# A change to a kernel

A Trainium2 kernel in raw Bass. Each change is traced through the code before it is run; then its result is given, and at the end why.

## The inputs

The reference program's inputs, by name, type and shape:

~~~text
x: float32 [32, 256, 256]
ctx_1024: float32 [32, 256, 256]
itok_BxS2_4_31999: int32 [32, 256]
ctxb_2048x64: float32 [32, 256, 64]
L0_xattn_A: float32 [64, 64]
L0_xattn_Bmat: float32 [256, 64]
L0_xattn_Cmat: float32 [64, 256]
L0_xattn_W_in: float32 [256, 256]
L0_xattn_b_in: float32 [256]
L0_xattn_W_qkv: float32 [768, 256]
L0_xattn_b_qkv: float32 [768]
L0_xattn_W_o: float32 [256, 256]
L0_xattn_b_o: float32 [256]
L0_xattn_W_prog: float32 [256, 64]
L0_xattn_b_prog: float32 [256]
L0_xattn_g1: float32 [256]
L0_xattn_beta1: float32 [256]
L0_xattn_g2: float32 [256]
L0_xattn_beta2: float32 [256]
~~~

## The kernel

This version passes the check below. Parts that the changes do not touch are left out, as marked.

~~~python
from contextlib import ExitStack
import concourse.bass as bass
from concourse import mybir
F32 = mybir.dt.float32
F32R = mybir.dt.float32r
ALU = mybir.AluOpType
ACT = mybir.ActivationFunctionType
AX = mybir.AxisListType
P = 128
EPS = 1e-5
def xattn_seq_kernel(nc, x, ctx_in, itok, probs, A, Bmat, Cmat, W_in, b_in, W_qkv, b_qkv, W_o, b_o,
                     W_prog, b_prog, g1, beta1, g2, beta2, out):
    B, T, H = x.shape
    S = A.shape[0]
    PR = probs.shape[2]
    HD = 32
    NH = H // HD
    NG = H // P
    NJ = P // HD
    NC = T // P
    STACK = 7 * 16
    MR = 3 * HD
    SCALE = float(HD) ** -0.5
    TQ = P // B
    BS = 16
    TO = T // 4
    GB = 4
    NK = TO // BS
    assert 2 * S == P and NK * 2 * GB == B and NK % 2 == 0
    stack = ExitStack()
    with stack:
        def sb(name, shape, dt=F32):
            return stack.enter_context(nc.sbuf_tensor(name, shape, dt))
        def sem(name):
            return stack.enter_context(nc.semaphore(name))
        def sem2(name):
            return [sem(f"{name}{i}") for i in range(2)]
        ident = sb("ident", [P, P])
# ... lines 39 to 42 left out
        wT_hi = sb("wT_hi", [P, NG, 3 * H], F32R)
        wT_lo = sb("wT_lo", [P, NG, 3 * H], F32R)
        woT = sb("woT", [P, NG, H])
# ... lines 46 to 48 left out
        vecs = sb("vecs", [P, 5, NG])
        bqk_perm = sb("bqk_perm", [P, 4])
        bv_nat = sb("bv_nat", [P, NG])
        bqk = sb("bqk", [P, 4])
        bv = sb("bv", [P, NG])
        bu = sb("bu", [P, 1])
        bo = sb("bo", [P, H])
        sel_batch = sb("sel_batch", [P, B])
        prob_part = sb("prob_part", [P, PR])
        prob_meanT = sb("prob_meanT", [PR, B])
        mod_rows = sb("mod_rows", [B, H])
        x_in = sb("x_in", [P, 2, NC, H])
# ... lines 61 to 89 left out
        resid = sb("resid", [P, B, NC, H])
        spare = iter(range(3, B))
        def in_resid(rows, a, width):
            return resid[0:rows, next(spare)].rearrange("p c h -> p (c h)")[:, 0:a * width]\
                .rearrange("p (a w) -> p a w", a=a)
        wqkv_nat = resid[:, 0:3].rearrange("p b c h -> p (b c) h")
        wo_nat = in_resid(P, NG, H)
        win_nat = in_resid(P, NG, H)
        bmat = in_resid(P, NG, S)
        a_twice = in_resid(S, 1, P)
        wprog_nat = in_resid(P, NG, PR)
        bo_row = in_resid(P, 1, H)
        bprog_row = in_resid(B, 1, H)
        yu = sb("yu", [P, T, B])
        yu_free = yu[:].rearrange("p t b -> p (t b)")
        prob_in = yu_free[:, 0:T // TQ * PR]
        wT = yu_free[:, 4096:4096 + NG * 3 * H].rearrange("p (k c) -> p k c", k=NG)
        wu_raw = yu_free[:, 6144:6144 + NG * S].rearrange("p (k s) -> p k s", k=NG)
        wprogT = yu_free[0:PR, 7168:7168 + H]
        ring = cn[:].rearrange("p a c h -> p (a c h)").rearrange("p (t b) -> p t b", b=B)
        yu_stage = xn[:, 0].rearrange("p c h -> p (c h)").rearrange("p (b t) -> p b t", t=TO)
        out_tile = [x_in[:].rearrange("p a c h -> p (a c) h"), c_in[:].rearrange("p a c h -> p (a c) h")]
        unit = [stack.enter_context(nc.psum_tensor(f"unit{i}", [P, NJ, T], F32)) for i in range(2)]
        bank = [stack.enter_context(nc.psum_tensor(f"bank{i}", [P, 2, T], F32)) for i in range(4)]
        bank_x, bank_c = bank[0:2]
        bank_o = bank[2:4]
        mod_dram = nc.dram_tensor("mod_scratch", [B, H], F32).ap()
        weights_in = sem("weights_in")
        wqkv_in = sem("wqkv_in")
        probs_in = sem("probs_in")
        mod_out = sem("mod_out")
        consts_pool = sem("consts_pool")
        consts_dve = sem("consts_dve")
        set_t = sem("set_t")
        set_e = sem("set_e")
        xc_in = sem2("xc_in")
        mod_in = sem2("mod_in")
        stats1_done = sem("stats1_done")
        norm1_done = sem("norm1_done")
        resid_pre = sem("resid_pre")
# ... lines 130 to 178 left out
        def wait(eng, s, value):
            if isinstance(value, int) and value <= 0:
                return
            eng.wait_ge(s, value)
        def wait_apart(eng, s, value):
            if isinstance(value, int) and value <= 0:
                return
            eng.wait_ge(s, value)
            if not isinstance(value, int):
                eng.nop(nofuse=True)
        def slots(eng, one_slot, first=-4):
            for s in range(first, 3):
                one_slot(s, s // 2, s % 2)
            with eng.Fori(1, B // 2 - 3) as i:
                one_slot(2 * i + 1, i, 1)
                one_slot(2 * i + 2, i + 1, 0)
            for s in range(B - 5, B + 2):
                one_slot(s, s // 2, s % 2)
        def has(s, lead):
            return not isinstance(s, int) or 0 <= s + lead < B
        block = stack.enter_context(nc.Block())
        @block.sync
        def _(sp):
            loads = [
                (wo_nat, W_o.rearrange("(r p) h -> p r h", p=P)),
                (win_nat, W_in.rearrange("(r p) h -> p r h", p=P)),
                (bmat, Bmat.rearrange("(r p) s -> p r s", p=P)),
                (a_twice[:, 0, 0:S], A), (a_twice[:, 0, S:P], A),
                (wprog_nat, W_prog.rearrange("(r p) s -> p r s", p=P)),
                (c2[0:S, :], Cmat), (c2[S:P, :], Cmat),
                (bo_row[:, 0], b_o.rearrange("(a h) -> a h", a=1).broadcast_to([P, H])),
                (bprog_row[:, 0], b_prog.rearrange("(a h) -> a h", a=1).broadcast_to([B, H])),
                (bv_nat[:], b_qkv[2 * H:3 * H].rearrange("(g p) -> p g", p=P)),
            ]
            for n, v in enumerate((g1, beta1, g2, beta2, b_in)):
                loads.append((vecs[:, n, :], v.rearrange("(g p) -> p g", p=P)))
            perm = b_qkv[0:2 * H].rearrange("(g j d) -> j d g", j=NJ, d=HD)
            for j in range(NJ):
                loads.append((bqk_perm[j:P:NJ, :], perm[j]))
            assert len(loads) == 20
            def load_xc(b, parity):
                wait_apart(sp, norm1_done, b - 1)
                wait_apart(sp, resid_pre, b - 1)
                sp.dma_start(x_in[:, parity], x[b].rearrange("(c p) h -> p c h", p=P)
                             if isinstance(b, int) else
                             x[bass.ds(b, 1)].rearrange("a (c p) h -> p (a c) h", p=P)).then_inc(xc_in[parity], 16)
                sp.dma_start(c_in[:, parity], ctx_in[b].rearrange("(c p) h -> p c h", p=P)
                             if isinstance(b, int) else
                             ctx_in[bass.ds(b, 1)].rearrange("a (c p) h -> p (a c) h", p=P)).then_inc(xc_in[parity], 16)
            sp.dma_start(wqkv_nat, W_qkv.rearrange("(r p) h -> p r h", p=P)).then_inc(wqkv_in, 16)
            load_xc(0, 0)
            load_xc(1, 1)
            sp.dma_start(prob_in, probs.rearrange("b (k t) s -> (b k) (t s)", k=TQ)).then_inc(probs_in, 16)
            for dst, src in loads:
                sp.dma_start(dst, src, allow_slow_non_contiguous=True).then_inc(weights_in, 16)
            def one_slot(s, pair, parity):
                other = 1 - parity
                if has(s, 4):
                    load_xc(s + 4, parity)
                if isinstance(s, int) and s == 0:
                    sp.wait_ge(set_e, 12)
                    sp.dma_start(mod_dram, mod_rows[:]).then_inc(mod_out, 16)
                    sp.wait_ge(mod_out, 16)
                if has(s, -1):
                    wait_apart(sp, resid_done, s - 2)
                    sp.dma_start(mod_b[:, other, :],
                                 (mod_dram[s - 1:s] if isinstance(s, int) else mod_dram[bass.ds(s - 1, 1)])
                                 .broadcast_to([P, H])).then_inc(mod_in[other], 16)
                if has(s, 1):
                    wait_apart(sp, logit_psum, 4 * s)
                    sp.dma_start(q_stack[other][MR:MR + NH].bitcast(F32).rearrange("p j g (n w) -> p (j g n) w", w=P),
                                 zeros[:].unsqueeze(1).broadcast_to([NH, NJ * NG * T // P, P]))\
                        .then_inc(stack_in[other], 16)
                    for n, (ready, dst) in enumerate(((q_split, q_stack), (k_split, k_stack))):
                        wait_apart(sp, ready, s + 2)
                        for r in range(3):
                            lo = r == (1 if n == 0 else 2)
                            src = (qk_lo if lo else qk_hi)[:, n].bitcast(F32).rearrange("p g t -> p (g t)")
                            sp.dma_start(dst[other][HD * r:HD * r + HD].bitcast(F32)
                                         .rearrange("p j g t -> p j (g t)"), src).then_inc(stack_in[other], 16)
            slots(sp, one_slot, first=-2)
            for c in range(T // TO):
                with sp.Fori(0, NK) as k:
                    for g in range(2):
                        wait_apart(sp, out_done[g], NK * c + k + 2)
                        sp.dma_start(out[bass.ds(2 * GB * k + GB * g, GB), TO * c:TO * c + TO].rearrange("b t h -> t b h"),
                                     out_tile[g][TO * (c % 2):TO * (c % 2) + TO]).then_inc(stored[g], 16)
            for g in range(2):
                sp.wait_ge(stored[g], 16 * (B // (2 * GB) * (T // TO) + 1))
        @block.gpsimd
        def _(pool):
            pool.memset(ident[:], 0.0).then_inc(consts_pool, 1)
            pool.memset(sel_batch[:], 1.0 / T).then_inc(consts_pool, 1)
            pool.wait_ge(consts_pool, 2)
            pool.affine_select(out=ident[:], in_=ident[:], compare_op=ALU.not_equal, fill=1.0, base=0,
                               pattern=[[-1, P]], channel_multiplier=1).then_inc(consts_pool, 1)
            pool.affine_select(out=sel_batch[:], in_=sel_batch[:], compare_op=ALU.is_ge, fill=0.0, base=0,
                               pattern=[[-TQ, B]], channel_multiplier=1).then_inc(consts_pool, 1)
            pool.wait_ge(consts_pool, 4)
            pool.affine_select(out=sel_batch[:], in_=sel_batch[:], compare_op=ALU.is_ge, fill=0.0, base=TQ - 1,
                               pattern=[[TQ, B]], channel_multiplier=-1).then_inc(consts_pool, 1)
            pool.wait_ge(consts_pool, 5)
            pool.memset(neg_max[:], 0.0).then_inc(consts_pool, 1)
            pool.memset(zeros[:], 0.0).then_inc(consts_pool, 1)
            pool.wait_ge(consts_pool, 7)
            for n in range(2):
                pool.tensor_copy(k_stack[n][MR:P], ident[MR:P, MR:MR + NH].rearrange("p (g j) -> p j g", j=NJ)
                                 .unsqueeze(3).broadcast_to([P - MR, NJ, NG, T])).then_inc(consts_pool, 1)
            pool.wait_ge(consts_pool, 9)
            pool.wait_ge(consts_dve, 2)
            def one_slot(s, pair, parity):
                other = 1 - parity
                def take_residual():
                    wait(pool, stats1_done, s + 4)
                    for c in range(NC):
                        dst = resid[:, s + 3, c] if isinstance(s, int) else resid[:, bass.ds(s + 3, 1), c]
                        a = x_in[:, other, c]
                        bb = bo[:]
                        if not isinstance(s, int):
                            a = a.unsqueeze(1)
                            bb = bb.unsqueeze(1)
                        last = pool.tensor_tensor(dst, a, bb, ALU.add)
                    last.then_inc(resid_pre, 1)
                if has(s, 1):
                    for n, (ready, split, hi, lo) in enumerate(((xT_done, x_split, xnT_hi, xnT_lo),
                                                                (cT_done, c_split, cnT_hi, cnT_lo))):
                        wait(pool, ready, s + 2)
                        pool.tensor_tensor(lo[:], qk32[:, n], hi[:].bitcast(F32), ALU.subtract)\
                            .then_inc(split, 1)
                    if has(s, 0):
                        wait(pool, stack_in[parity], STACK * (pair + 1))
                    for n, (ready, split) in enumerate(((q_done, q_split), (k_done, k_split))):
                        wait(pool, ready, s + 2)
                        pool.tensor_tensor(qk_lo[:, n], qk32[:, n], qk_hi[:, n].bitcast(F32), ALU.subtract)\
                            .then_inc(split, 1)
                if has(s, 3) and has(s, -1):
                    take_residual()
                if has(s, -1):
                    wait(pool, x1_done, s)
                    wait(pool, mod_in[other], 16 * (pair + parity))
                    for c in range(NC):
                        dst = resid[:, s - 1, c] if isinstance(s, int) else resid[:, bass.ds(s - 1, 1), c]
                        a, bb = x1[:, c], mod_b[:, other]
                        if not isinstance(s, int):
                            a, bb = a.unsqueeze(1), bb.unsqueeze(1)
                        last = pool.tensor_tensor(dst, a, bb, ALU.add)
                    last.then_inc(resid_done, 1)
                if has(s, -1):
# ... lines 327 to 330 left out
                    for c in range(NC):
                        last = pool.tensor_scalar(xn2[:, c], x1[:, c], nmean2[:, c:c + 1], rstd2[:, c:c + 1],
                                                  ALU.add, ALU.mult)
                    last.then_inc(norm2_done, 1)
                if has(s, 3):
                    wait(pool, stats1_done, s + 4)
                    pool.tensor_tensor(rstd1[:, other], rstd1[:, other], minus_half[:], ALU.pow)\
                        .then_inc(pool_pow1, 1)
                    wait(pool, pool_pow1, s + 4)
                    wait(pool, xT_psum, s + 2)
                    wait_apart(pool, cT_psum, s + 2)
                    for n, (src, dst) in enumerate(((x_in, xn), (c_in, cn))):
                        for c in range(NC):
                            m = 2 * n + c
                            last = pool.tensor_scalar(dst[:, other, c], src[:, other, c],
                                                      nmean1[:, other, m:m + 1], rstd1[:, other, m:m + 1],
                                                      ALU.add, ALU.mult)
                    last.then_inc(norm1_done, 1)
                if has(s, 3) and not has(s, -1):
                    wait(pool, set_e, 13)
                    take_residual()
            slots(pool, one_slot)
            def load_u(k, h):
                wait_apart(pool, z_ready, BS * (k - 1) + 1)
                pool.tensor_copy(ring[S:P, BS * h:BS * h + BS, :], yu[S:P, bass.ds(BS * k, BS), :]).then_inc(u_loaded, 1)
            pool.wait_ge(resid_done, B)
            pool.wait_ge(cT_psum, B)
            pool.wait_ge(u_done, B)
            load_u(0, 0)
            load_u(1, 1)
            with pool.Fori(1, T // (2 * BS)) as i:
                for h in range(2):
                    load_u(2 * i + h, h)
        @block.scalar
        def _(act):
            act.wait_ge(set_e, 13)
            def split_in(s, pair, parity, n, ready, used, done):
                wait(act, ready, s + 2)
                wait(act, used, s + 2)
                if has(s, 0):
                    wait(act, stack_in[parity], STACK * (pair + 1))
                for dst in (qk32, qk_hi):
                    for g in range(NG):
                        last = act.activation(dst[:, n, g], bank_x[:, g], ACT.Identity,
                                              bias=bqk[:, 2 * n + g:2 * n + g + 1])
                last.then_inc(done, 1)
            def one_slot(s, pair, parity):
                other = 1 - parity
                if has(s, 1):
                    wait(act, xT_psum, s + 2)
                    wait(act, q_psum, s + 1)
                    wait(act, q_split, s + 1)
                    act.activation(qk32[:, 0], bank_x[:], ACT.Identity)
                    act.activation(xnT_hi[:], bank_x[:], ACT.Identity).then_inc(xT_done, 1)
                if has(s, -2):
                    wait(act, u_psum, s - 1)
                    dst = yu[S:P, :, s - 2:s - 1] if isinstance(s, int) else yu[S:P, :, bass.ds(s - 2, 1)]
                    act.activation(dst, bank_o[0][S:P, 0, :].unsqueeze(2), ACT.Identity,
                                   bias=bu[S:P, :]).then_inc(u_done, 1)
                if has(s, 1):
                    wait(act, cT_psum, s + 2)
                    wait(act, k_psum, s + 1)
                    wait(act, v_psum, s + 1)
                    wait(act, k_split, s + 1)
                    act.activation(qk32[:, 1], bank_c[:], ACT.Identity)
                    act.activation(cnT_hi[:], bank_c[:], ACT.Identity).then_inc(cT_done, 1)
                    split_in(s, pair, parity, 0, q_psum, x_split, q_done)
                if has(s, 0):
                    wait(act, maxT0_psum, s + 1)
                    act.activation(q_stack[parity][MR:MR + NH, :, :, 0:P].rearrange("p j g t -> p (j g) t"),
                                   unit[0][MR:MR + NH, 0:1, 0:P].broadcast_to([NH, NH, P]), ACT.Identity)\
                        .then_inc(maxT0_done, 1)
                if has(s, 1):
                    wait(act, v_psum, s + 2)
                    wait(act, pv_psum, 4 * s)
                    act.activation(v_sb[:, 1 - parity], bank_c[:], ACT.Identity).then_inc(v_done, 1)
                if has(s, 1):
                    split_in(s, pair, parity, 1, k_psum, c_split, k_done)
                if has(s, 0):
                    for n in range(4):
                        g, c = divmod(n, 2)
                        wait(act, logit_psum, 4 * s + n + 1)
                        wait(act, pv_psum, 4 * s + n - 1)
                        act.activation(probs_exp[n % 2][:], unit[n % 2][:], ACT.Exp,
                                       scale=SCALE).then_inc(exp_done, 1)
                if has(s, -1):
                    wait(act, x2T_psum, s)
                    wait(act, u_psum, s - 1)
                    act.activation(xn2T[:], bank_x[:], ACT.Identity).then_inc(x2T_done, 1)
            slots(act, one_slot)
            act.wait_ge(x2T_done, B)
# ... lines 422 to 431 left out
        def _(dve):
            dve.memset(ones_hd[:], 1.0).then_inc(consts_dve, 1)
            dve.memset(minus_half[:], -0.5)
            dve.memset(rsum[:], 0.0).then_inc(consts_dve, 1)
            for g in range(2):
                dve.memset(count_start[:, 2 * g:2 * g + 1], 0.0).then_inc(out_done[g], 1)
                dve.memset(count_start[:, 2 * g + 1:2 * g + 2], 0.0).then_inc(stored[g], 16)
            dve.memset(count_start[:, 4:5], 0.0).then_inc(ring_free, 2)
            dve.wait_ge(consts_dve, 2)
            for n in range(2):
                dve.tensor_copy(q_stack[n][MR:P].rearrange("p j g t -> p j (g t)"),
                                rsum[MR:P].rearrange("p g t -> p (g t)").unsqueeze(1)
                                .broadcast_to([P - MR, NJ, NG * T])).then_inc(consts_dve, 1)
            def statistics(b, pair, parity):
                wait(dve, xc_in[parity], 32 * (pair + 1))
                wait(dve, stats1_done, b)
                wait(dve, norm1_done, b - 1)
                for n, src in enumerate((x_in, c_in)):
                    for c in range(NC):
                        last = dve.bn_stats(stat1[:, 2 * n + c], src[:, parity, c])
                last.then_inc(dve_stat1, 1)
                wait_apart(dve, dve_stat1, b + 1)
                for m in range(4):
                    last = dve.bn_aggr(mv1[:, parity, m], stat1[:, m])
                last.then_inc(dve_mv1, 1)
                wait(dve, dve_mv1, b + 1)
                dve.tensor_scalar(nmean1[:, parity], mv1[:, parity, :, 0], -1.0, None, ALU.mult)
                dve.tensor_scalar(rstd1[:, parity], mv1[:, parity, :, 1], EPS, None, ALU.add)\
                    .then_inc(stats1_done, 1)
            statistics(0, 0, 0)
            for r in range(6):
                dve.wait_ge(set_t, r // 2 + 1)
                src = (unit[0], unit[1], bank_x)[r // 2]
                flat = (src[:].rearrange("p a b -> p (a b)"))[:, 256 * (r % 2):256 * (r % 2) + 256]
                flat = flat.rearrange("p (k c) -> p k c", k=NG)
                dst = wT[:, :, P * r:P * r + P]
                if r < 4:
                    for k in range(NG):
                        ins = dve.tensor_copy(dst[:, k].rearrange("p (d j) -> p d j", j=NJ),
                                              flat[:, k].rearrange("p (j d) -> p d j", j=NJ))
                else:
                    ins = dve.tensor_copy(dst, flat)
                ins.then_inc(set_e, 1)
            dve.wait_ge(probs_in, 16)
            dve.tensor_reduce(prob_part[:], prob_in.rearrange("p (t s) -> p s t", s=PR), AX.X, ALU.add)\
                .then_inc(consts_dve, 1)
            dve.wait_ge(weights_in, 16 * 20)
            statistics(1, 0, 1)
            dve.wait_ge(set_t, 4)
            for r in range(NG):
                ins = dve.tensor_copy(woT[:, :, P * r:P * r + P],
                                      bank_c[:, r].rearrange("p (k c) -> p k c", k=NG))
            ins.then_inc(set_e, 1)
            dve.wait_ge(set_t, 5)
            dve.tensor_copy(wprogT, bank[2][0:PR, 0, :])
            dve.tensor_copy(aT2[:], bank[2][:, 1, 0:S])
            dve.tensor_copy(wu_raw, bank[3][:, 0, 0:NG * S].rearrange("p (k s) -> p k s", k=NG))
            dve.tensor_copy(prob_meanT[:], bank[3][0:PR, 1, 0:B]).then_inc(set_e, 1)
            dve.wait_ge(set_t, 6)
            dve.tensor_tensor(bqk[:], bank_x[:, 0, 0:4], bqk_perm[:], ALU.add).then_inc(set_e, 1)
            dve.tensor_tensor(bv[:], bank_x[:, 0, 4:6], bv_nat[:], ALU.add).then_inc(set_e, 1)
            dve.tensor_copy(bu[S:P, :], bank_x[S:P, 0, 8:9]).then_inc(set_e, 1)
            dve.wait_ge(set_t, 7)
            dve.tensor_tensor(mod_rows[:], bank[2][0:B, 0, :], bprog_row[:, 0], ALU.add).then_inc(set_e, 1)
            dve.wait_ge(set_t, 8)
            dve.tensor_tensor(bo[:], bank_c[:, 0], bo_row[:, 0], ALU.add).then_inc(set_e, 1)
            for k in range(NG):
                dve.tensor_scalar(wT[:, k], wT[:, k], vecs[:, 0, k:k + 1], None, ALU.mult)
                ins = dve.tensor_scalar(wu[:, k], wu_raw[:, k], vecs[:, 2, k:k + 1], None, ALU.mult)
            ins.then_inc(set_e, 1)
            dve.wait_ge(set_e, 14)
            dve.tensor_copy(wT_hi[:], wT).then_inc(set_e, 1)
            dve.wait_ge(set_e, 15)
            dve.tensor_tensor(wT_lo[:], wT, wT_hi[:].bitcast(F32), ALU.subtract).then_inc(set_e, 1)
            def one_slot(s, pair, parity):
                other = 1 - parity
                def normalise(b, g):
                    wait(dve, pv_psum, 4 * b + 2 * g + 2)
                    if g == 0:
                        wait(dve, y_psum, b)
                    dve.reciprocal(rsum[:, g], bank_o[g][:, 1]).then_inc(rsum_done, 1)
                    wait(dve, rsum_done, 2 * b + g + 1)
                    dve.tensor_tensor(oT[:, g], bank_o[g][:, 0], rsum[:, g], ALU.mult).then_inc(oT_done, 1)
                if has(s, 0):
                    for n in range(4):
                        g, c = divmod(n, 2)
                        wait(dve, score_psum, 4 * s + n + 1)
                        if n == 0:
                            wait(dve, maxT1_psum, s)
                        dve.tensor_reduce(neg_max[:, c, MR + NJ * g:MR + NJ * g + NJ], unit[n % 2][:], AX.X, ALU.max,
                                          negate=True).then_inc(max_done, 1)
                    wait(dve, maxT1_psum, s + 1)
                    dve.tensor_copy(q_stack[parity][MR:MR + NH, :, :, P:T].rearrange("p j g t -> p (j g) t"),
                                    unit[1][MR:MR + NH, 0:1, P:T].broadcast_to([NH, NH, P])).then_inc(maxT1_done, 1)
                if has(s, 4):
                    statistics(s + 4, pair + 2, parity)
                if has(s, -1):
                    wait(dve, y_psum, s)
                    wait(dve, resid_done, s - 1)
                    wait(dve, norm2_done, s - 1)
                    wait(dve, resid_pre, s)
                    if isinstance(s, int):
                        dve.tensor_tensor(x1[:], bank_c[:], resid[:, s - 1], ALU.add).then_inc(x1_done, 1)
                    else:
                        dve.tensor_tensor(x1[:].unsqueeze(1), bank_c[:].unsqueeze(1), resid[:, bass.ds(s - 1, 1)], ALU.add)\
                            .then_inc(x1_done, 1)
                    wait(dve, x1_done, s)
                    for c in range(NC):
                        last = dve.bn_stats(stat2[:, c], x1[:, c])
                    last.then_inc(dve_stat2, 1)
                    wait_apart(dve, dve_stat2, s)
                    for c in range(NC):
                        last = dve.bn_aggr(mv2[:, c], stat2[:, c])
                    last.then_inc(dve_mv2, 1)
                    wait(dve, norm2_done, s - 1)
                    wait_apart(dve, dve_mv2, s)
                    dve.tensor_scalar(nmean2[:], mv2[:, :, 0], -1.0, None, ALU.mult)
                    dve.tensor_scalar(rstd2[:], mv2[:, :, 1], EPS, None, ALU.add).then_inc(stats2_done, 1)
                if has(s, 0):
                    normalise(s, 0)
                    normalise(s, 1)
            slots(dve, one_slot, first=-2)
            def write_back(k, h):
                wait(dve, y_ready, BS * k + BS + 1)
                dve.tensor_copy(yu[0:S, bass.ds(BS * k, BS), :], ring[0:S, BS * h:BS * h + BS, :]).then_inc(ring_free, 1)
            def outputs(c, k):
                q = NK * c + k
                dve.wait_ge(ring_free, NK * (c + 1) + 2)
                dve.tensor_copy(yu_stage, yu[:, TO * c:TO * c + TO, bass.ds(2 * GB * k, 2 * GB)]
                                .rearrange("p t b -> p b t")).then_inc(stage_done, 1)
                rows = slice(TO * (c % 2), TO * (c % 2) + TO)
                for g in range(2):
                    wait_apart(dve, stored[g], 16 * q + 16)
                    wait_apart(dve, out_psum, 2 * q + g + 1)
                    dve.tensor_tensor(out_tile[g][rows], unit[g][rows],
                                      resid[rows, bass.ds(2 * GB * k + GB * g, GB), c // 2], ALU.add)\
                        .then_inc(out_done[g], 1)
# ... lines 569 to 584 left out
        def _(pe):
            pe.wait_ge(consts_pool, 3)
            pe.wait_ge(wqkv_in, 16)
            for r in range(6):
                dst = (unit[0], unit[1], bank_x)[r // 2][:].rearrange("p a b -> p (a b)")
                for k in range(NG):
                    c = 256 * (r % 2) + P * k
                    last = pe.transpose(dst[:, c:c + P], wqkv_nat[:, r, P * k:P * k + P], ident[:])
                if r % 2:
                    last.then_inc(set_t, 1)
            pe.wait_ge(weights_in, 16 * 20)
            for r in range(NG):
                for k in range(NG):
                    last = pe.transpose(bank_c[:, r, P * k:P * k + P], wo_nat[:, r, P * k:P * k + P], ident[:])
            last.then_inc(set_t, 1)
            for r in range(NG):
                pe.transpose(bank[2][0:PR, 0, P * r:P * r + P], wprog_nat[:, r], ident[:])
            pe.transpose(bank[2][:, 1, 0:S], a_twice[:, 0], ident[0:S, 0:S])
            for k in range(NG):
                for m in range(NG):
                    pe.matmul(bank[3][:, 0, S * k:S * k + S], win_nat[:, m, P * k:P * k + P], bmat[:, m],
                              start=(m == 0), stop=(m == NG - 1))
            pe.wait_ge(consts_dve, 5)
            pe.wait_ge(consts_pool, 5)
            pe.matmul(bank[3][0:PR, 1, 0:B], prob_part[:], sel_batch[:], start=True, stop=True).then_inc(set_t, 1)
            pe.wait_ge(set_e, 8)
            for r in range(6):
                for k in range(NG):
                    pe.matmul(bank_x[:, 0, r:r + 1], wT[:, k, P * r:P * r + P], vecs[:, 1, k:k + 1],
                              start=(k == 0), stop=(k == NG - 1))
            for k in range(NG):
                pe.matmul(bank_x[S:P, 0, 8:9], wu_raw[:, k], vecs[:, 3, k:k + 1], start=(k == 0), stop=False)
            for m in range(NG):
                last = pe.matmul(bank_x[S:P, 0, 8:9], bmat[:, m], vecs[:, 4, m:m + 1], start=False, stop=(m == NG - 1))
            last.then_inc(set_t, 1)
            pe.matmul(bank[2][0:B, 0, :], prob_meanT[:], wprogT, start=True, stop=True).then_inc(set_t, 1)
            pe.wait_ge(set_e, 10)
            for k in range(NG):
                last = pe.matmul(bank_c[:, 0], bv[:, k:k + 1].broadcast_to([P, P]), woT[:, k],
                                 start=(k == 0), stop=(k == NG - 1))
            last.then_inc(set_t, 1)
            pe.wait_ge(set_e, 16)
            pe.wait_ge(consts_dve, 4)
            def transposes(src, other, dst):
                for c in range(NC):
                    for k in range(NG):
                        last = pe.transpose(dst[:, k, P * c:P * c + P], src[:, other, c, P * k:P * k + P], ident[:])
                return last
            def product3(bnk, left, right, low_ready, value):
                for n, (a, w) in enumerate(((0, 0), (0, 1), (1, 0))):
                    if a:
                        wait(pe, low_ready, value)
                    for m in range(2):
                        for k in range(NG):
                            last = pe.matmul(bnk[:, m], left(a, w, k, m), right(a, w, k),
                                             start=(n == 0 and m == 0 and k == 0),
                                             stop=(n == 2 and m == 1 and k == NG - 1))
                return last
            def project(n, bnk, src, low_ready, value):
                return product3(bnk, lambda a, w, k, g: (wT_lo if w else wT_hi)[:, k, H * n + P * g:H * n + P * g + P],
                                lambda a, w, k: src[a][:, k], low_ready, value)
            def project_v(low_ready, value):
                return product3(bank_c, lambda a, w, k, c: (cnT_lo if a else cnT_hi)[:, k, P * c:P * c + P],
                                lambda a, w, k: (wT_lo if w else wT_hi)[:, k, 2 * H:3 * H], low_ready, value)
            def one_slot(s, pair, parity):
                other = 1 - parity
                def scores(b, parity, n):
                    g, c = divmod(n, 2)
                    if n < 2:
                        wait(pe, exp_done, 4 * b - 1 + n)
                    else:
                        wait(pe, max_done, 4 * b + n - 1)
                    for j in range(NJ):
                        last = pe.matmul(unit[n % 2][:, j], q_stack[parity][:, j, g, P * c:P * c + P],
                                         k_stack[parity][:, j, g], start=True, stop=True)
                    last.then_inc(score_psum, 1)
                def maxima(c, done):
                    wait(pe, max_done, 4 * s + 3 + c)
                    pe.transpose(unit[c][0:MR + NH, 0, P * c:P * c + P], neg_max[:, c], ident[:]).then_inc(done, 1)
                def logits(n):
                    g, c = divmod(n, 2)
                    if n == 0:
                        wait(pe, maxT0_done, s + 1)
                        wait(pe, maxT1_done, s + 1)
                    elif n > 1:
                        wait(pe, exp_done, 4 * s + n - 1)
                    for j in range(NJ):
                        last = pe.matmul(unit[n % 2][:, j], k_stack[parity][:, j, g, P * c:P * c + P],
                                         q_stack[parity][:, j, g], start=True, stop=True)
                    last.then_inc(logit_psum, 1)
# ... lines 675 to 689 left out
                if has(s, 1):
                    wait(pe, norm1_done, s + 2)
                    wait(pe, k_done, s + 1)
                    wait(pe, x2T_done, s - 1)
                    transposes(xn, other, bank_x).then_inc(xT_psum, 1)
                if has(s, -2):
                    wait(pe, x2T_done, s - 1)
                    wait(pe, oT_done, 2 * s - 1 if has(s, -1) else 2 * B)
                    for k in range(NG):
                        last = pe.matmul(bank_o[0][S:P, 0, :], wu[:, k], xn2T[:, k], start=(k == 0), stop=(k == NG - 1))
                    last.then_inc(u_psum, 1)
                if has(s, 1):
                    wait(pe, v_done, s + 1)
                    wait(pe, x1_done, s - 1)
                    transposes(cn, other, bank_c).then_inc(cT_psum, 1)
                if has(s, 0):
                    scores(s, parity, 2)
                if has(s, 1):
                    wait(pe, xT_done, s + 2)
                    project(0, bank_x, (xnT_hi, xnT_lo), x_split, s + 2).then_inc(q_psum, 1)
                if has(s, 0):
                    scores(s, parity, 3)
# ... lines 712 to 717 left out
                if has(s, 1):
                    wait(pe, q_done, s + 2)
                    project(1, bank_x, (cnT_hi, cnT_lo), c_split, s + 2).then_inc(k_psum, 1)
                if has(s, 0):
                    logits(0)
# ... lines 723 to 741 left out
                if has(s, -1):
                    wait(pe, norm2_done, s)
                    if has(s, 1):
                        wait(pe, k_done, s + 2)
                    else:
                        wait(pe, x2T_done, s - 1)
                    for c in range(NC):
                        for k in range(NG):
                            last = pe.transpose(bank_x[:, k, P * c:P * c + P], xn2[:, c, P * k:P * k + P], ident[:])
                    last.then_inc(x2T_psum, 1)
                if has(s, 1):
                    wait(pe, stack_in[other], STACK * (pair + parity + 1))
                    scores(s + 1, other, 0)
                    scores(s + 1, other, 1)
            slots(pe, one_slot)
            def output(c, k, n):
                q, g = NK * c + k, n // GB
                if n == 0:
                    pe.wait_ge(stage_done, q + 1)
                if n % GB == 0:
                    pe.wait_ge(out_done[g], q + 1)
                prod = pe.matmul(unit[g][TO * (c % 2):TO * (c % 2) + TO, n % GB], yu_stage[:, n], c2[:],
                                 start=True, stop=True)
                if n % GB == GB - 1:
                    prod.then_inc(out_psum, 1)
            for c in range(T // TO):
                with pe.Fori(0, NK // 2) as i:
                    for h in range(2):
                        k = 2 * i + h
                        pe.wait_ge(u_loaded, NK * c + k + 1)
                        for j in range(BS):
                            pe.wait_ge(y_ready, TO * c + BS * k + j + 1)
                            pe.matmul(bank[j % 2][0:S, 0, 0:B], aT2[:], ring[:, (BS * h + j - 1) % (2 * BS), :],
                                      start=True, stop=True).then_inc(z_ready, 1)
                            if c > 0 and j >= BS - 2 * GB:
                                output(c - 1, k, j - (BS - 2 * GB))
# ... lines 778 to 780 left out
_INS = ["x", "ctx_1024", "itok_BxS2_4_31999", "ctxb_2048x64", "L0_xattn_A", "L0_xattn_Bmat", "L0_xattn_Cmat",
        "L0_xattn_W_in", "L0_xattn_b_in", "L0_xattn_W_qkv", "L0_xattn_b_qkv", "L0_xattn_W_o", "L0_xattn_b_o",
        "L0_xattn_W_prog", "L0_xattn_b_prog", "L0_xattn_g1", "L0_xattn_beta1", "L0_xattn_g2", "L0_xattn_beta2"]
def kernel(**inputs):
# ... lines 785 to 790 left out
    for name in _INS:
        a = np.ascontiguousarray(inputs[name])
        arrays[f"in_{name}"] = a
        args.append(nc.dram_tensor(f"in_{name}", a.shape, mb.dt.from_np(a.dtype), kind="ExternalInput").ap())
    out = nc.dram_tensor("out_0", inputs["x"].shape, mb.dt.float32, kind="ExternalOutput").ap()
# ... lines 796 to 799 left out
~~~

## The check

Each version is built for the chip and then run in the instruction-level simulator with its race detector on. The run must end, and the outputs must be finite and agree with the reference within bounds. A version can fail by a data race, a semaphore race, a deadlock, NaN or inf, wrong values, a read of memory that it has not written, or a refusal by the build. The simulator fills memory that was never written with NaN and refuses most reads of bytes that still belong to an earlier tile.

## Change 1, to the kernel above

~~~diff
--- before.py
+++ after.py
@@ -116,7 +116,11 @@
         mod_dram = nc.dram_tensor("mod_scratch", [B, H], F32).ap()
         weights_in = sem("weights_in")
         wqkv_in = sem("wqkv_in")
+        vecs_in = sem("vecs_in")
         probs_in = sem("probs_in")
+        w_ready = sem("w_ready")
+        bias_psum = sem("bias_psum")
+        bias_ready = sem("bias_ready")
         mod_out = sem("mod_out")
         consts_pool = sem("consts_pool")
         consts_dve = sem("consts_dve")
@@ -208,14 +212,14 @@
                 (c2[0:S, :], Cmat), (c2[S:P, :], Cmat),
                 (bo_row[:, 0], b_o.rearrange("(a h) -> a h", a=1).broadcast_to([P, H])),
                 (bprog_row[:, 0], b_prog.rearrange("(a h) -> a h", a=1).broadcast_to([B, H])),
-                (bv_nat[:], b_qkv[2 * H:3 * H].rearrange("(g p) -> p g", p=P)),
             ]
+            early = [(bv_nat[:], b_qkv[2 * H:3 * H].rearrange("(g p) -> p g", p=P))]
             for n, v in enumerate((g1, beta1, g2, beta2, b_in)):
-                loads.append((vecs[:, n, :], v.rearrange("(g p) -> p g", p=P)))
+                early.append((vecs[:, n, :], v.rearrange("(g p) -> p g", p=P)))
             perm = b_qkv[0:2 * H].rearrange("(g j d) -> j d g", j=NJ, d=HD)
             for j in range(NJ):
-                loads.append((bqk_perm[j:P:NJ, :], perm[j]))
-            assert len(loads) == 20
+                early.append((bqk_perm[j:P:NJ, :], perm[j]))
+            assert len(early) == 10 and len(loads) == 10
             def load_xc(b, parity):
                 wait_apart(sp, norm1_done, b - 1)
                 wait_apart(sp, resid_pre, b - 1)
@@ -227,16 +231,18 @@
                              ctx_in[bass.ds(b, 1)].rearrange("a (c p) h -> p (a c) h", p=P)).then_inc(xc_in[parity], 16)
             sp.dma_start(wqkv_nat, W_qkv.rearrange("(r p) h -> p r h", p=P)).then_inc(wqkv_in, 16)
             load_xc(0, 0)
+            for dst, src in early:
+                sp.dma_start(dst, src, allow_slow_non_contiguous=True).then_inc(vecs_in, 16)
             load_xc(1, 1)
             sp.dma_start(prob_in, probs.rearrange("b (k t) s -> (b k) (t s)", k=TQ)).then_inc(probs_in, 16)
             for dst, src in loads:
                 sp.dma_start(dst, src, allow_slow_non_contiguous=True).then_inc(weights_in, 16)
             def one_slot(s, pair, parity):
                 other = 1 - parity
-                if has(s, 4):
+                if has(s, 4) and not (isinstance(s, int) and s < 0):
                     load_xc(s + 4, parity)
                 if isinstance(s, int) and s == 0:
-                    sp.wait_ge(set_e, 12)
+                    sp.wait_ge(set_e, 10)
                     sp.dma_start(mod_dram, mod_rows[:]).then_inc(mod_out, 16)
                     sp.wait_ge(mod_out, 16)
                 if has(s, -1):
@@ -256,7 +262,12 @@
                             src = (qk_lo if lo else qk_hi)[:, n].bitcast(F32).rearrange("p g t -> p (g t)")
                             sp.dma_start(dst[other][HD * r:HD * r + HD].bitcast(F32)
                                          .rearrange("p j g t -> p j (g t)"), src).then_inc(stack_in[other], 16)
-            slots(sp, one_slot, first=-2)
+                if isinstance(s, int) and s == -1:
+                    load_xc(2, 0)
+                    load_xc(3, 1)
+            sp.wait_ge(consts_pool, 7)
+            sp.wait_ge(consts_dve, 4)
+            slots(sp, one_slot, first=-1)
             for c in range(T // TO):
                 with sp.Fori(0, NK) as k:
                     for g in range(2):
@@ -288,13 +299,13 @@
             pool.wait_ge(consts_dve, 2)
             def one_slot(s, pair, parity):
                 other = 1 - parity
-                def take_residual():
-                    wait(pool, stats1_done, s + 4)
+                def take_residual(b, buf):
+                    wait(pool, stats1_done, b + 1)
                     for c in range(NC):
-                        dst = resid[:, s + 3, c] if isinstance(s, int) else resid[:, bass.ds(s + 3, 1), c]
-                        a = x_in[:, other, c]
+                        dst = resid[:, b, c] if isinstance(b, int) else resid[:, bass.ds(b, 1), c]
+                        a = x_in[:, buf, c]
                         bb = bo[:]
-                        if not isinstance(s, int):
+                        if not isinstance(b, int):
                             a = a.unsqueeze(1)
                             bb = bb.unsqueeze(1)
                         last = pool.tensor_tensor(dst, a, bb, ALU.add)
@@ -311,8 +322,15 @@
                         wait(pool, ready, s + 2)
                         pool.tensor_tensor(qk_lo[:, n], qk32[:, n], qk_hi[:, n].bitcast(F32), ALU.subtract)\
                             .then_inc(split, 1)
-                if has(s, 3) and has(s, -1):
-                    take_residual()
+                if isinstance(s, int) and s == -1:
+                    pool.wait_ge(set_e, 11)
+                    take_residual(0, 0)
+                    take_residual(1, 1)
+                elif isinstance(s, int) and s == 0:
+                    take_residual(2, 0)
+                    take_residual(3, 1)
+                elif has(s, 3) and has(s, 0):
+                    take_residual(s + 3, other)
                 if has(s, -1):
                     wait(pool, x1_done, s)
                     wait(pool, mod_in[other], 16 * (pair + parity))
@@ -346,9 +364,6 @@
                                                       nmean1[:, other, m:m + 1], rstd1[:, other, m:m + 1],
                                                       ALU.add, ALU.mult)
                     last.then_inc(norm1_done, 1)
-                if has(s, 3) and not has(s, -1):
-                    wait(pool, set_e, 13)
-                    take_residual()
             slots(pool, one_slot)
             def load_u(k, h):
                 wait_apart(pool, z_ready, BS * (k - 1) + 1)
@@ -363,7 +378,7 @@
                     load_u(2 * i + h, h)
         @block.scalar
         def _(act):
-            act.wait_ge(set_e, 13)
+            act.wait_ge(bias_ready, 2)
             def split_in(s, pair, parity, n, ready, used, done):
                 wait(act, ready, s + 2)
                 wait(act, used, s + 2)
@@ -472,15 +487,26 @@
                 else:
                     ins = dve.tensor_copy(dst, flat)
                 ins.then_inc(set_e, 1)
+            dve.wait_ge(vecs_in, 16 * 10)
+            dve.wait_ge(set_e, 6)
+            for k in range(NG):
+                dve.tensor_scalar(wT_hi[:, k], wT[:, k], vecs[:, 0, k:k + 1], None, ALU.mult).then_inc(w_ready, 1)
+            dve.wait_ge(w_ready, NG)
+            for k in range(NG):
+                dve.scalar_tensor_tensor(wT_lo[:, k], wT[:, k], vecs[:, 0, k:k + 1], wT_hi[:, k].bitcast(F32),
+                                         ALU.mult, ALU.subtract).then_inc(w_ready, 1)
+            dve.wait_ge(bias_psum, 1)
+            dve.tensor_tensor(bqk[:], bank[3][:, 0, 0:4], bqk_perm[:], ALU.add).then_inc(bias_ready, 1)
+            dve.tensor_tensor(bv[:], bank[3][:, 0, 4:6], bv_nat[:], ALU.add).then_inc(bias_ready, 1)
+            statistics(1, 0, 1)
             dve.wait_ge(probs_in, 16)
             dve.tensor_reduce(prob_part[:], prob_in.rearrange("p (t s) -> p s t", s=PR), AX.X, ALU.add)\
                 .then_inc(consts_dve, 1)
-            dve.wait_ge(weights_in, 16 * 20)
-            statistics(1, 0, 1)
+            dve.wait_ge(weights_in, 16 * 10)
             dve.wait_ge(set_t, 4)
             for r in range(NG):
                 ins = dve.tensor_copy(woT[:, :, P * r:P * r + P],
-                                      bank_c[:, r].rearrange("p (k c) -> p k c", k=NG))
+                                      unit[0][:, r].rearrange("p (k c) -> p k c", k=NG))
             ins.then_inc(set_e, 1)
             dve.wait_ge(set_t, 5)
             dve.tensor_copy(wprogT, bank[2][0:PR, 0, :])
@@ -488,21 +514,14 @@
             dve.tensor_copy(wu_raw, bank[3][:, 0, 0:NG * S].rearrange("p (k s) -> p k s", k=NG))
             dve.tensor_copy(prob_meanT[:], bank[3][0:PR, 1, 0:B]).then_inc(set_e, 1)
             dve.wait_ge(set_t, 6)
-            dve.tensor_tensor(bqk[:], bank_x[:, 0, 0:4], bqk_perm[:], ALU.add).then_inc(set_e, 1)
-            dve.tensor_tensor(bv[:], bank_x[:, 0, 4:6], bv_nat[:], ALU.add).then_inc(set_e, 1)
-            dve.tensor_copy(bu[S:P, :], bank_x[S:P, 0, 8:9]).then_inc(set_e, 1)
+            dve.tensor_copy(bu[S:P, :], unit[1][S:P, 0, 0:1]).then_inc(set_e, 1)
             dve.wait_ge(set_t, 7)
             dve.tensor_tensor(mod_rows[:], bank[2][0:B, 0, :], bprog_row[:, 0], ALU.add).then_inc(set_e, 1)
             dve.wait_ge(set_t, 8)
-            dve.tensor_tensor(bo[:], bank_c[:, 0], bo_row[:, 0], ALU.add).then_inc(set_e, 1)
+            dve.tensor_tensor(bo[:], unit[1][:, 2], bo_row[:, 0], ALU.add).then_inc(set_e, 1)
             for k in range(NG):
-                dve.tensor_scalar(wT[:, k], wT[:, k], vecs[:, 0, k:k + 1], None, ALU.mult)
                 ins = dve.tensor_scalar(wu[:, k], wu_raw[:, k], vecs[:, 2, k:k + 1], None, ALU.mult)
             ins.then_inc(set_e, 1)
-            dve.wait_ge(set_e, 14)
-            dve.tensor_copy(wT_hi[:], wT).then_inc(set_e, 1)
-            dve.wait_ge(set_e, 15)
-            dve.tensor_tensor(wT_lo[:], wT, wT_hi[:].bitcast(F32), ALU.subtract).then_inc(set_e, 1)
             def one_slot(s, pair, parity):
                 other = 1 - parity
                 def normalise(b, g):
@@ -592,39 +611,47 @@
                     last = pe.transpose(dst[:, c:c + P], wqkv_nat[:, r, P * k:P * k + P], ident[:])
                 if r % 2:
                     last.then_inc(set_t, 1)
-            pe.wait_ge(weights_in, 16 * 20)
-            for r in range(NG):
-                for k in range(NG):
-                    last = pe.transpose(bank_c[:, r, P * k:P * k + P], wo_nat[:, r, P * k:P * k + P], ident[:])
-            last.then_inc(set_t, 1)
-            for r in range(NG):
-                pe.transpose(bank[2][0:PR, 0, P * r:P * r + P], wprog_nat[:, r], ident[:])
-            pe.transpose(bank[2][:, 1, 0:S], a_twice[:, 0], ident[0:S, 0:S])
-            for k in range(NG):
-                for m in range(NG):
-                    pe.matmul(bank[3][:, 0, S * k:S * k + S], win_nat[:, m, P * k:P * k + P], bmat[:, m],
-                              start=(m == 0), stop=(m == NG - 1))
-            pe.wait_ge(consts_dve, 5)
-            pe.wait_ge(consts_pool, 5)
-            pe.matmul(bank[3][0:PR, 1, 0:B], prob_part[:], sel_batch[:], start=True, stop=True).then_inc(set_t, 1)
-            pe.wait_ge(set_e, 8)
+            pe.wait_ge(set_e, 6)
+            pe.wait_ge(vecs_in, 16 * 10)
             for r in range(6):
                 for k in range(NG):
-                    pe.matmul(bank_x[:, 0, r:r + 1], wT[:, k, P * r:P * r + P], vecs[:, 1, k:k + 1],
-                              start=(k == 0), stop=(k == NG - 1))
-            for k in range(NG):
-                pe.matmul(bank_x[S:P, 0, 8:9], wu_raw[:, k], vecs[:, 3, k:k + 1], start=(k == 0), stop=False)
-            for m in range(NG):
-                last = pe.matmul(bank_x[S:P, 0, 8:9], bmat[:, m], vecs[:, 4, m:m + 1], start=False, stop=(m == NG - 1))
-            last.then_inc(set_t, 1)
-            pe.matmul(bank[2][0:B, 0, :], prob_meanT[:], wprogT, start=True, stop=True).then_inc(set_t, 1)
-            pe.wait_ge(set_e, 10)
-            for k in range(NG):
-                last = pe.matmul(bank_c[:, 0], bv[:, k:k + 1].broadcast_to([P, P]), woT[:, k],
-                                 start=(k == 0), stop=(k == NG - 1))
-            last.then_inc(set_t, 1)
-            pe.wait_ge(set_e, 16)
+                    last = pe.matmul(bank[3][:, 0, r:r + 1], wT[:, k, P * r:P * r + P], vecs[:, 1, k:k + 1],
+                                     start=(k == 0), stop=(k == NG - 1))
+            last.then_inc(bias_psum, 1)
+            pe.wait_ge(w_ready, 2 * NG)
             pe.wait_ge(consts_dve, 4)
+            def setup_rest():
+                pe.wait_ge(weights_in, 16 * 10)
+                for r in range(NG):
+                    for k in range(NG):
+                        last = pe.transpose(unit[0][:, r, P * k:P * k + P], wo_nat[:, r, P * k:P * k + P], ident[:])
+                last.then_inc(set_t, 1)
+                for r in range(NG):
+                    pe.transpose(bank[2][0:PR, 0, P * r:P * r + P], wprog_nat[:, r], ident[:])
+                pe.transpose(bank[2][:, 1, 0:S], a_twice[:, 0], ident[0:S, 0:S])
+                pe.wait_ge(bias_ready, 2)
+                for k in range(NG):
+                    for m in range(NG):
+                        pe.matmul(bank[3][:, 0, S * k:S * k + S], win_nat[:, m, P * k:P * k + P], bmat[:, m],
+                                  start=(m == 0), stop=(m == NG - 1))
+                pe.wait_ge(consts_dve, 5)
+                pe.wait_ge(consts_pool, 5)
+                pe.matmul(bank[3][0:PR, 1, 0:B], prob_part[:], sel_batch[:], start=True, stop=True)\
+                    .then_inc(set_t, 1)
+                pe.wait_ge(set_e, 8)
+                for k in range(NG):
+                    pe.matmul(unit[1][S:P, 0, 0:1], wu_raw[:, k], vecs[:, 3, k:k + 1], start=(k == 0), stop=False)
+                for m in range(NG):
+                    last = pe.matmul(unit[1][S:P, 0, 0:1], bmat[:, m], vecs[:, 4, m:m + 1],
+                                     start=False, stop=(m == NG - 1))
+                last.then_inc(set_t, 1)
+                pe.matmul(bank[2][0:B, 0, :], prob_meanT[:], wprogT, start=True, stop=True).then_inc(set_t, 1)
+                for k in range(NG):
+                    last = pe.matmul(unit[1][:, 2], bv[:, k:k + 1].broadcast_to([P, P]), woT[:, k],
+                                     start=(k == 0), stop=(k == NG - 1))
+                last.then_inc(set_t, 1)
+                pe.wait_ge(set_e, 12)
+                pe.wait_ge(consts_pool, 9)
             def transposes(src, other, dst):
                 for c in range(NC):
                     for k in range(NG):
@@ -749,6 +776,8 @@
                         for k in range(NG):
                             last = pe.transpose(bank_x[:, k, P * c:P * c + P], xn2[:, c, P * k:P * k + P], ident[:])
                     last.then_inc(x2T_psum, 1)
+                if isinstance(s, int) and s == -1:
+                    setup_rest()
                 if has(s, 1):
                     wait(pe, stack_in[other], STACK * (pair + parity + 1))
                     scores(s + 1, other, 0)
~~~

### Trace

1. The diff, in order.
- Names: new semaphores `vecs_in`, `w_ready`, `bias_psum`, `bias_ready`.
- SP loads: split into `early` (`bv_nat`, `vecs`, `bqk_perm`; `vecs_in`) and `loads` (`weights_in`); `early` goes after `load_xc(0, 0)`.
- SP slots: no `load_xc` for s < 0, `set_e` wait 12 to 10, batches 2 and 3 loaded at the end of s = -1, two new waits, `first=-1`.
- Pool: `take_residual(b, buf)` writes `resid`, increments `resid_pre`; batches 0, 1 at s = -1, 2, 3 at s = 0, `s + 3` afterwards; the tail block goes.
- Scalar: start gate becomes `bias_ready` 2.
- Vector: `wT_hi`/`wT_lo` straight from `wT`; `bqk`, `bv` from `bank[3]`; `woT` from `unit[0]`; `bu`, `bo` from `unit[1]`.
- PE: biases in `bank[3]`, then the remaining setup as `setup_rest()` inside slot -1.

2. DMA counts. `loads` keeps `wo_nat`, `win_nat`, `bmat`, two `a_twice`, `wprog_nat`, two `c2`, `bo_row`, `bprog_row`: 10. `early` has 1 + 5 + 4 = 10. The waits of 160 need every DMA of each list, as the Trainium skill's DMA page demands of a full count.

3. `set_e` recounted: six wT copies give 6, `woT` 7, the group ending in `prob_meanT` 8, `bu` 9, `mod_rows` 10, `bo` 11, `wu` 12. SP's 10 covers `mod_rows`, pool's 11 covers `bo`, PE's 12 covers `wu`. `set_t`: 3 after the first transposes, wo 4, prob 5, u bias 6, mod 7, bo 8. Vector waits 4, 5, 6, 7, 8 in that order.

4. Are the new weight operands ordered? Vector waits `set_e` 6 (wT written) and `vecs_in` 160, writes `wT_hi`, waits `w_ready` 2, then computes `wT * g - wT_hi`. The inputs of `scalar_tensor_tensor` are SBUF from partition 0, and its scalar is a `[P, 1]` column. `wT` is never scaled in place now, so PE's bias matmuls read the raw weights, as they did before. PE holds for `w_ready` 4 before any projection. The values equal the former copy-then-subtract form.

5. Does bank reuse collide? With T = 256 each `bank` is 2 KiB, one bank, and each `unit` is two banks, j = 0, 1 and j = 2, 3.
- `bank[3]` receives bias columns 0:6; Vector reads them after `bias_psum`; PE next writes that bank after `bias_ready` 2.
- `unit[0]` and `unit[1]` were emptied by Vector before `set_e` 6, which PE waits for. `unit[0][:, r]` is read after `set_t` 4, and scores write it only after `set_e` 12.
- Vector reads `unit[1][S:P, 0, 0:1]` while PE may write `unit[1][:, 2]`: the first bank against the second, so disjoint.
- `bank[2]` gets the mod product after `set_e` 8, when Vector has read its earlier contents; it is then read after `set_t` 7 while PE is on `unit[1]`.
- `bank_x` is free after `set_e` 6. `bank_c` no longer takes part in setup.
The bias groups are closed one after another, so a later `start` clearing bits costs nothing.

6. Is `setup_rest` reachable without Vector's slots? PE slot -1 needs `norm1_done` 1. Pool gives that at s = -3 from `stats1_done` 1. Pool s = -2 needs `stats1_done` 2, and `statistics(1, 0, 1)` follows `bias_psum`, given by PE before its slots. Scalar needs `bias_ready` 2, also earlier. Vector then gives `consts_dve` 5 and blocks at `set_t` 4 while PE, pool and scalar do slot -1 on their own. In `setup_rest` PE's waits (`consts_dve` 5, `set_e` 8, `set_e` 12) alternate with Vector's set_t waits and none faces backwards. `woT` is covered by `set_e` 8, `bv` by `bias_ready`.

7. Do loads of batches 2 and 3 deadlock? SP at s = -1 waits `q_split` 1, `k_split` 1, which pool gives before `take_residual(0, 0)`. Pool waits `set_e` 11, then `resid_pre` becomes 2. `load_xc(2, 0)` needs norm 1 and pre 1; `load_xc(3, 1)` needs 2 and 2. Both are met before pool blocks for `stats1_done` 3. Vector's `statistics(2)` sees `xc_in[0]` 64, `statistics(3)` sees `xc_in[1]` 64 and norm 2.

8. SP at s = 0: `load_xc(4, 0)` needs `resid_pre` 3, which now comes from pool slot 0, later than before. Does pool need SP's slot 0 first? Pool waits `xT_done` 2, `cT_done` 2, `stack_in[0]` 112 (filled at SP s = -1), `q_done` 2, `k_done` 2. PE's k projection precedes `logits(0)` and the end-of-slot wait on `stack_in[1]`. Vector's maxima and the `maxT1_done` copy precede `statistics(4)`. So `k_done` 2 arrives without SP. Lines 712 to 717 and 723 to 741 are left out; the printed dependencies show no loop. `take_residual(3, 1)` needs `stats1_done` 4, from step 7.

9. Steady and last slots: s = 1 takes batch 4, a middle symbolic slot takes `s + 3` in buffer `other`, s = B-4 takes B-1. Total B increments. `load_xc(5, 1)` at s = 1 needs pre 4, given at pool s = 0. Vector's x1 for batch s-1 needs `resid_pre` s, always covered.

10. Does an early residual overwrite setup data? `resid[:, 0:3]` holds `wqkv_nat`, slots 3 to 9 the other natural weights, with `bo_row` in 8 and `bprog_row` in 9. All their reads precede `set_e` 11: the last is the `bo` add itself. Pool waits 11 before its first write. The `yu` overlays: scalar first writes `yu[S:P]` at s = 2 after `u_psum`, which follows PE's `set_e` 12, after every `wT`, `prob_in` and `wu_raw` read. `bu` at `set_e` 9 rides the same chain.

11. Waits lost with removed blocks. SP's slot -1 zero DMA reads `zeros` and writes `q_stack` rows 96 onward; formerly the load waits covered it. The new `consts_pool` 7 and `consts_dve` 4 cover both. `k_stack` constant rows are read by scores only after PE's `consts_pool` 9; Vector's first `neg_max` write follows `score_psum`, hence the same wait. `wu` reads `wu_raw` after `set_t` 6, which PE raised after `set_e` 8. Scalar's slot -1 touches only evacuation buffers and `bqk`, covered by `bias_ready`.

12. Semaphore meetings: each new semaphore has one incrementing engine, or one full DMA count. `xc_in[0]` is raised again only after `norm1_done` 1, past Vector's wait for 32; `xc_in[1]` only after norm 2.

13. No fault found. The riskiest new access is pool's write of `resid[:, 0]` and onward over setup weights, closed by `pool.wait_ge(set_e, 11)`; next is the delayed `resid_pre` 3, closed by the k projection's place before the wait on `stack_in[other]`. The forecast is a pass, with the left-out slot lines as residual doubt.

Verdict before the run: it passes the check (chance of passing: 87 in 100).

### Result

The version passed the check.

## Why change 1 passed

A near version failed with a data race:

~~~text
RaceCondition: Single-core race (core 0)
READ(yu) without proper synchronization with prior op WRITE(yu) which is DVE instruction #21, but this READ is only synchronized with DVE instructions through #18.
Prior Instruction I-1561 : DVE TensorCopy wait:S[set_t]>=1 out=[dt.float32@yu_set+4096:[[8192, 128], [1, 128]]] in=[dt.float32@unit0_set:[[1024, 128], [1, 32], [32, 4]]] 
[cut]
~~~

From that version to this one:

~~~diff
--- before.py
+++ after.py
@@ -266,4 +266,6 @@
                     load_xc(2, 0)
                     load_xc(3, 1)
+            sp.wait_ge(consts_pool, 7)
+            sp.wait_ge(consts_dve, 4)
             slots(sp, one_slot, first=-1)
             for c in range(T // TO):
@@ -487,4 +489,5 @@
                 ins.then_inc(set_e, 1)
             dve.wait_ge(vecs_in, 16 * 10)
+            dve.wait_ge(set_e, 6)
             for k in range(NG):
                 dve.tensor_scalar(wT_hi[:, k], wT[:, k], vecs[:, 0, k:k + 1], None, ALU.mult).then_inc(w_ready, 1)
@@ -649,4 +652,5 @@
                 last.then_inc(set_t, 1)
                 pe.wait_ge(set_e, 12)
+                pe.wait_ge(consts_pool, 9)
             def transposes(src, other, dst):
                 for c in range(NC):
~~~

The weakest place is the Vector engine reading its own fresh writes. It fills `wT`, a view of `yu` from element 4096, and now soon reads it for `wT_hi`. `dve.wait_ge(set_e, 6)` keeps this right, since each of the six r trips ends in one increment of `set_e`.

The near version lacks that line. Its message names a `yu` write that waits on `set_t` 1 and reads `unit0`: the first wT copy. Counting Vector instructions without waits gives 10 constant setups, 4 `bn_stats`, 4 `bn_aggr`, 2 `tensor_scalar`, then this copy as #21. "through #18" is the last `bn_aggr`, covered by the `dve_mv1` wait. The reader is cut from the message; it is likely the `wT_hi` `tensor_scalar`, as PE's bias matmuls wait `set_e` 6 themselves.

The deciding rule comes from the message and from the Trainium skill's VectorE page: the DRAIN does not make a same-engine read-after-write safe, and a semaphore does. The wait on `vecs_in` orders only DMAs. Before change 1 the scaling came after `set_t` 8, which PE raised after waiting `set_e` 8 and 10, so the copies were ordered through PE. Step 10's `set_e` 11 guards the residual writes. Whether the near version gives stale values on a chip: not run.

The trace in hindsight. The forecast was right. Step 4 decided it: it quotes "Vector waits `set_e` 6 (wT written)" before the write of `wT_hi`, and the near version's message shows that this wait is needed. Step 13 ranked the pool's `resid` write as riskiest and did not name this same-engine read. Step 8 rested partly on left-out lines 712 to 717 and 723 to 741; the pass settles its deadlock doubt for the simulator. The pass likewise closes the bank reuse of step 5 and the lost waits of step 11 there, and says nothing about the chip.

To carry over. When setup work is moved forward so that an engine reads a buffer it has just written itself, check that a completion wait on those writes still stands between them. Such a wait may have come only indirectly, through another engine, in the old order.
